# A change to a kernel

A Trainium2 kernel in raw Bass. Each change is traced through the code before it is run; then its result is given, and at the end why.

## The inputs

From the reference program:

~~~python
kernel_name = 'mk_gps_d1_gnn_r8_a1f707'
~~~

The reference program's inputs, by name, type and shape:

~~~text
x: float32 [1250, 512]
src: int32 [40000]
dst: int32 [40000]
edge_attr_20: float32 [40000, 20]
edge_attr_3: float32 [40000, 3]
edge_weight: float32 [40000]
L0_gnn_W_in2f_s: float32 [128, 128]
L0_gnn_W_in2f_v: float32 [128, 128]
L0_gnn_Wf1: float32 [20, 128]
L0_gnn_bf1: float32 [128]
L0_gnn_Wf2: float32 [128, 768]
L0_gnn_bf2: float32 [768]
L0_gnn_W1_s: float32 [256, 128]
L0_gnn_W1_v: float32 [256, 128]
L0_gnn_W2_s: float32 [128, 128]
L0_gnn_W2_v: float32 [128, 128]
L0_mix_Wq: float32 [512, 512]
L0_mix_bq: float32 [512]
L0_mix_Wk: float32 [512, 512]
L0_mix_bk: float32 [512]
L0_mix_Wv: float32 [512, 512]
L0_mix_bv: float32 [512]
L0_mix_Wo: float32 [512, 512]
L0_mix_bo: float32 [512]
L0_mix_gamma: float32 [512]
L0_mix_beta: float32 [512]
L0_ffn_router_w: float32 [8, 512]
L0_ffn_w_gate: float32 [8, 512, 1024]
L0_ffn_w_up: float32 [8, 512, 1024]
L0_ffn_w_down: float32 [8, 1024, 512]
~~~

## The kernel

This version passes the check below. Parts that the changes do not touch are left out, as marked.

~~~python
from contextlib import ExitStack
import concourse.bass as bass
from concourse import mybir
import numpy as np
F32 = mybir.dt.float32
BF16 = mybir.dt.bfloat16
I32 = mybir.dt.int32
U32 = mybir.dt.uint32
ALU = mybir.AluOpType
ACT = mybir.ActivationFunctionType
AX = mybir.AxisListType
P = 128
N, D = 1250, 512
NC_, CR = 10, 125
DJ = D // P
E = 40000
EP, EC = 125, 320
assert EP * EC == E
EF = E // P
# ... lines 20 to 25 left out
GC = FG * QC
NF = -(-NQ // FG)
W = 32
NG = -(-N // P)
TS = P // W
NB = NG * TS
assert N <= W * NB
DIV_S = 16
DIV_M = -(-2 ** DIV_S // NB)
assert N * DIV_M < 2 ** 24 and all((n * DIV_M) >> DIV_S == n // NB for n in range(N))
# ... lines 36 to 43 left out
SCOLS = -(-SMAX // P)
# ... lines 45 to 52 left out
ZI = len(RUNS)
assert all((NB + (q == RUNS[0][1])) * (w // q - 1) + (q == RUNS[0][1]) <= P for w, q in RUNS)
H = 8
EX, HID = 8, 1024
HM = HID // P
BLK = 128
HALF = BLK // 2
NBLK = 2 * N // BLK + 3 * EX + 2
LOG2 = float(np.log(2.0))
Y0 = float(1.0 / np.sqrt(4.0 * np.pi))
Y1 = float(np.sqrt(3.0 / (4.0 * np.pi)))
# ... lines 64 to 69 left out
C_ID, C_TRI, C_IOTA = 0, P, 2 * P
C_REV = C_IOTA + NB
C_ONE = C_REV + EX
C_TILE = C_ONE + P
C_RANK = C_TILE + SCOLS
NKEEP = C_RANK + P
C_TRI2 = NKEEP
C_PICK = C_TRI2 + P
C_REACH = C_PICK + ZI * NB
C_INV = C_REACH + ZI
C_OWN = C_INV + ZI
C_MASK = C_OWN + ZI
# ... lines 82 to 88 stand in the diff
    c[:, C_TRI:C_TRI + P] = np.triu(np.ones((P, P)), 1)
    c[:, C_IOTA:C_IOTA + NB] = np.arange(NB)
    c[:, C_REV:C_REV + EX] = EX - np.arange(EX)
# ... lines 92 to 98 stand in the diff
    pick = c[:, C_PICK:C_REACH].reshape(P, ZI, NB)
    for d, (w, q) in enumerate(RUNS):
        m = w // q - 1
        b, k = p // m, p % m
        used = b < NB
        pick[p[used], d, b[used]] = 1.0
        c[:, C_REACH + d] = np.where(used, (k + 1) * q, 1)
        c[:, C_OWN + d] = np.where(used, -(k + 1), 0)
        c[:, C_INV + d] = 1.0 / q
        c[:, C_MASK + d] = np.full(P, w - 1, np.int32).view(np.float32)
# ... lines 109 to 117 left out
        self.eng, self.sem, self.n = eng, sem, 0
# ... lines 119 to 125 left out
def gps_layer(nc, t, out):
    ctx = ExitStack()
    with ctx:
        def sb(name, shape, dt=F32):
            return ctx.enter_context(nc.sbuf_tensor(name, shape, dt))
        def sem(name):
            return ctx.enter_context(nc.semaphore(name))
# ... lines 133 to 139 stand in the diff
        const = sb("const", [P, NKEEP])
        ident = const[:, C_ID:C_ID + P]
        xrow = sb("xrow", [P, NC_, D])
        stats = sb("stats", [P, NC_, 6])
        mv = sb("mv", [P, NC_, 2])
        rstd = sb("rstd", [P, NC_])
        small = sb("small", [P, 4])
        st_group = sb("st_group", [1, SCOLS * P // (NS // TS), 8], I32)
        scratch = sb("scratch", [P, TS * SCOLS * P])
        st_tile = scratch[0:1, :].bitcast(I32).rearrange("p (s j) -> p s j", j=TS)
        passes = sb("passes", [1, 1], I32)
        perm = sb("perm", [1, NB], I32)
        pair = sb("pair", [P, 2, NC_, 2])
        slot_f = sb("slot_f", [P, 2, NC_])
        slots = sb("slots", [P, 2, NC_], I32)
        tok_b = sb("tok_b", [P, NC_, 2], BF16)
        starts = sb("starts", [1, 2 * EX + 1], I32)
        bias = sb("bias", [P, D])
        wf2 = sb("wf2", [P, D])
# ... lines 159 to 174 left out
        def wait_alone(eng, s, value):
            eng.wait_ge(s, value)
            eng.sem_inc(passed, 1)
# ... lines 178 to 185 left out
        with ExitStack() as inner:
            def sbi(name, shape, dt=F32):
                return inner.enter_context(nc.sbuf_tensor(name, shape, dt))
            to_i = sbi("to_i", [P, EK], I32)
            sconst = sbi("sconst", [P, NCONST - NKEEP])
            at_i = sbi("at_i", [P, EK], I32)
            at_f = sbi("at_f", [P, EK])
            bk = sbi("bk", [P, EK], BF16)
            from_i = sbi("from_i", [P, EK], I32)
# ... lines 195 to 200 left out
            place = sbi("place", [P, EK], I32)
            tri_b, sel_b, col_b = sbi("tri_b", [P, P], BF16), sbi("sel_b", [P, NB], BF16), sbi("col_b", [P, P + NB - 1], BF16)
            cnt_i, nt, off, end = sbi("edges_i", [P, 1], I32), sbi("nt", [P, 1]), sbi("off", [P, 1]), sbi("end", [P, 1])
# ... lines 204 to 206 left out
            tail_i, rest_i, zero_at = sbi("tail_i", [P, ZI], I32), sbi("rest_i", [P, ZI], I32), sbi("zero_at", [P, ZI], I32)
            nrow = sbi("nrow", [P, 3, NB])
            key_row, key, rank = sbi("key_row", [P // 2, NB]), sbi("key", [P // 2, 1]), sbi("rank", [P // 2, 1])
            beats, order = sbi("beats", [P // 2, NB]), sbi("order", [P // 2, NB])
            sorted_ = sbi("sorted", [P // 2, 3, NB])
            ns, ends, first = sbi("ns", [P, NG]), sbi("ends", [P, NG]), sbi("first", [P, NG])
            past, inside = sbi("past", [P, SCOLS, NG]), sbi("inside", [P, SCOLS, NG])
            tile0, tile1 = sbi("tile0", [P, NG, TS]), sbi("tile1", [P, NG, TS])
            spread = sbi("spread", [P, TS, NG])
# ... lines 216 to 222 stand in the diff
            wf1 = sbi("wf1", [P, QC * P])
            fT = sbi("fT", [P, 2, FG, P])
            soft = sbi("soft", [P, 2, QC * P])
            eq = sbi("eq", [P, 2, QC, W])
            rec = sbi("rec", [P, 3, QC, RECW])
            ks = sbi("ks", [P, 2, D])
            x_space = sbi("x_space", [P, DJ * N + NC_ * D])
            xT = x_space[:, 0:DJ * N].rearrange("p (m n) -> p m n", m=DJ)
            xn = x_space[:, DJ * N:].rearrange("p (c d) -> p c d", c=NC_)
            wq, wk, wv, wo = (sbi(n, [P, DJ, D]) for n in ("wq", "wk", "wv", "wo"))
            rows = sbi("rows", [P, 5, D])
# ... lines 234 to 237 left out
            qT = spare[:, 0:DJ * N].rearrange("p (m n) -> p m n", m=DJ)
            ke = spare[:, DJ * N:DJ * N + 2 * D].rearrange("p (a d) -> p a d", a=2)
            kt_ = sbi("kt_", [P, 2, D])
# ... lines 241 to 261 left out
            var_ready, root_done, mean_s, pe_s = (sem(n_) for n_ in ("var_ready", "norm_root", "norm_done", "turned"))
            turned_copied, table_mm, table_copied, table_out = (
                sem("turned_copied"), sem("table_mm"), sem("table_copied"), [sem("table_out0"), sem("table_out1")])
            load_m, load_q, dump_made, zeros_out = sem("load_m"), sem("load_q"), sem("empty_slots"), sem("zero_rows_out")
# ... lines 266 to 297 left out
            def offsets(eng, g):
                if g == 0:
                    eng.wait_ge(tabs_done, 1)
                return {(g, j): v for j, v in enumerate(read_row(eng, perm[0:1, g * TS:(g + 1) * TS], 0, NB - 1))}
            assert PROJ_END <= NQ
            if True:
                @block.sync
                def _(sp):
                    flat = lambda n: t[n].rearrange("p t -> (p t)")
                    main = lambda n: flat(n)[0:P * EF].rearrange("(p t) -> p t", t=EF)
                    last = lambda n: flat(n)[P * EF:E].rearrange("(p t) -> p t", t=1)
# ... lines 309 to 311 left out
                    sp.dma_start(to_i[:ELAST, EF:EK], last("src")).then_inc(load_s, 16)
                    sp.dma_start(sconst[:], t["consts"][:, NKEEP:]).then_inc(load_c, 16)
                    sp.dma_start(const[:], t["consts"][:, 0:NKEEP]).then_inc(load_c, 16)
                    def edges(g):
                        c0, n_ = g * GC, min(GC, EF - g * GC)
                        sp.dma_start(raw[:, g % 2, 0:n_, :], rows_[0:P * EF, :].rearrange("(p t) r -> p t r", t=EF)[:, c0:c0 + n_, :]).then_inc(raw_in[g % 2], 16)
# ... lines 318 to 323 left out
                    for j in range(QC):
                        sp.dma_start(wf1[j * W:j * W + R, j * P:(j + 1) * P], t["L0_gnn_Wf1"]).then_inc(load_f, 16)
                        sp.dma_start(wf1[j * W + RONE:j * W + RONE + 1, j * P:(j + 1) * P], t["bf1"].rearrange("p o -> o p")).then_inc(load_f, 16)
                    sp.dma_start(from_i[:, 0:EF], main("dst")).then_inc(load_e, 16)
                    sp.dma_start(from_i[:ELAST, EF:EK], last("dst")).then_inc(load_e, 16)
# ... lines 329 to 333 left out
                    for u in range(NQ):
# ... lines 335 to 339 left out
                        if u == KEYS_IN:
# ... lines 341 to 343 left out
                            for i, n in enumerate(("bk", "bv", "bo", "gamma", "beta")):
                                sp.dma_start(rows[:, i, :], t[n].to_broadcast([P, D])).then_inc(load_m, 16)
                        if u == ZEROS_OUT:
                            sp.wait_ge(quad_mm, u)
                            sp.dma_start(z_rows[N:N + P, :], zeros[:, 0:D]).then_inc(zeros_out, 16)
                            sp.dma_start(acc[N:N + P, :], zeros[:, 0:D]).then_inc(zeros_out, 16)
                            sp.wait_ge(dump_made, 1)
                            sp.dma_start(slot_list.rearrange("(p b) o -> p (b o)", p=P), dump[:].rearrange("p b o -> p (b o)")).then_inc(zeros_out, 16)
                        if u == QUERIES_IN:
# ... lines 353 to 356 left out
                            sp.dma_start(bias[:], t["bf2"].to_broadcast([P, D])).then_inc(load_w, 16)
# ... lines 358 to 376 left out
                def _(pool):
# ... lines 378 to 392 left out
                    for d, (_, q) in enumerate(RUNS):
                        nc.gpsimd.indirect_dma_start(out=edge_list.rearrange("(g a) r -> g (a r)", a=q),
                                                     out_offset=bass.IndirectOffsetOnAxis(ap=zero_at[:, d:d + 1].bitcast(U32), axis=0),
                                                     in_=zeros[:, 0:q * RECW], in_offset=None, bounds_check=NT * P // q - 1, oob_is_err=False).then_inc(zeroed, 16)
                    for u in range(NQ):
# ... lines 398 to 402 left out
                        for j in range(min(QC, EK - u * QC)):
                            c = u * QC + j
                            n_ = P if c < EF else ELAST
                            nc.gpsimd.indirect_dma_start(
                                out=edge_list, out_offset=bass.IndirectOffsetOnAxis(ap=place[:n_, c:c + 1].bitcast(U32), axis=0),
                                in_=rec[:n_, u % 3, j, :], in_offset=None).then_inc(placed[u % 3], 16)
                @block.tensor
                def _(pe):
                    def quad(u):
# ... lines 412 to 418 left out
                        nc.tensor.matmul(HP[u % 2][:, 0:k_ * P // W], fT[:k_, g % 2, u % FG, :], wf1[:k_, 0:k_ * P // W], start=True, stop=True).then_inc(quad_mm, 1)
# ... lines 420 to 558 left out
                    nc.tensor.matmul(bank[MM][:, 320:321], sconst[:, C_TRI2 - NKEEP:C_TRI2 - NKEEP + P], nt[:], start=True, stop=True).then_inc(once_mm, 1)
# ... lines 560 to 623 left out
                def _(act):
# ... lines 625 to 629 left out
                    def copy_edges(g):
# ... lines 631 to 637 left out
                        nc.scalar.copy(fT[:, g % 2, 0:n_, :], TQ[:, 0:n_ * P].rearrange("p (i e) -> p i e", e=P)).then_inc(f_done, 1)
# ... lines 639 to 656 left out
                    def copy_table(c):
# ... lines 658 to 660 left out
                        nc.scalar.mul(tab[:CR, c % 2, :], bank[2][:CR, :], float(P) ** -0.5).then_inc(table_copied, 1)
# ... lines 662 to 679 left out
                    def copy_o(c):
# ... lines 681 to 685 left out
                        nc.scalar.copy(aoT[:, c % 2, :, :], bank[2][:, 0:DJ * CR].rearrange("p (j n) -> p j n", j=DJ)).then_inc(o_turned, 1)
# ... lines 687 to 691 left out
                    def copy_final(c):
# ... lines 693 to 695 left out
                        nc.scalar.copy(xc[:, c % 2], bank[2][:, 0:DJ * CR].rearrange("p (j n) -> p j n", j=DJ)).then_inc(x_cols, 1)
# ... lines 697 to 700 left out
                    nc.scalar.copy(sel_b[:], sconst[:, C_SEL - NKEEP:C_SEL - NKEEP + NB]).then_inc(cast_s, 1)
                    act.wait_ge(wf1_clear, 1)
                    for k in range(2):
                        z0, z1 = k * RUNS[0][1] * RECW // 2, (k + 1) * RUNS[0][1] * RECW // 2
                        nc.scalar.activation(zeros[:, z0:z1], half[:, 0:1].to_broadcast([P, z1 - z0]), ACT.Copy, scale=0.0).then_inc(zeros_made, 1)
# ... lines 706 to 738 left out
                def _(dve):
# ... lines 740 to 759 left out
                    def equal(u):
# ... lines 761 to 764 left out
                        nc.vector.tensor_tensor(eq[:, u % 2, 0:n_], iota.to_broadcast([P, n_, W]),
                                                at_f[:, u * QC:u * QC + n_].unsqueeze(2).to_broadcast([P, n_, W]), ALU.is_equal).then_inc(eq_done, 1)
                    def record_known(u):
# ... lines 768 to 775 left out
                        nc.vector.tensor_tensor(r[:, :, RO:RDST].rearrange("p j (v w) -> p j v w", v=4),
                                                eq[:, u % 2, 0:n_].unsqueeze(2).to_broadcast([P, n_, 4, W]),
                                                cc[:, u // FG % 2, u % FG * QC:u % FG * QC + n_, :].unsqueeze(3).to_broadcast([P, n_, 4, W]), ALU.mult).then_inc(hot_done, 1)
# ... lines 779 to 785 left out
                    def position(n_, b, c0, c1):
# ... lines 787 to 789 left out
                        nc.vector.copy_predicated(place_f[:, n_ % 2, c0:c1], member[:, b, c0:c1].bitcast(mybir.dt.uint16),
                                                  PB[n_ % RING][:, 0:c1 - c0]).then_inc(pos_read, 1)
                    def ranks():
                        h_ = P // 2
# ... lines 794 to 824 left out
                    def tables_b():
                        for j in range(SCOLS):
                            pick = inside[:, j, :].unsqueeze(1).to_broadcast([P, TS, NG])
# ... lines 828 to 869 left out
                    def normalise(c):
# ... lines 871 to 879 left out
                        for b in range(2):
                            o = bank[b][:CR, :].rearrange("p (g d) -> p g d", g=2)
                            for g in range(2):
                                h = 4 * b + 2 * g
                                ins = nc.vector.tensor_tensor(
                                    ao[:CR, c % 2, h * 64:(h + 2) * 64].rearrange("p (h d) -> p h d", h=2),
                                    o[:, g, 0:P].rearrange("p (h d) -> p h d", h=2),
                                    den[:CR, c % 2, h:h + 2].unsqueeze(2).to_broadcast([CR, 2, 64]), ALU.mult)
# ... lines 888 to 903 left out
                    def keep_folded(n_):
                        dve.wait_ge(once_mm, TABLES + 1 + n_)
                        if n_ == 0:
                            nc.vector.tensor_copy(kt_[:, 0, 0:3 * P], bank[4][:, 0:3 * P])
                            for w, m in ((routw, DJ), (rout_v, 3)):
                                ins = nc.vector.scalar_tensor_tensor(w[:], bank[5][:, 0:EX].unsqueeze(1).to_broadcast([P, m, EX]), -1.0 / D, w[:], ALU.mult, ALU.add)
# ... lines 910 to 924 left out
                    link(nc.vector.tensor_scalar(at_i[:], to_i[:], float(DIV_M), None, ALU.mult))
                    link(nc.vector.tensor_scalar(at_i[:], at_i[:], DIV_S, None, ALU.arith_shift_right))
                    link(nc.vector.scalar_tensor_tensor(bk[:], at_i[:], float(-NB), to_i[:], ALU.mult, ALU.add))
                    link(nc.vector.memset(bk[ELAST:, EF:EK], -1.0))
                    for b in range(NB):
                        nc.vector.tensor_scalar(member[:, b, :], bk[:], float(b), None, ALU.is_equal).then_inc(member_s, 1)
# ... lines 931 to 939 left out
                    link(nc.vector.tensor_scalar(cnt_i[:], cum[:, EK - 1:EK], float(P - 1), None, ALU.add))
# ... lines 941 to 944 left out
                    link(nc.vector.tensor_scalar(off[:], bank[MM][:, 320:321], float(P), float(P), ALU.mult, ALU.add))
                    nc.vector.tensor_tensor(end[:], off[:], cum[:, EK - 1:EK], ALU.add)
                    link(nc.vector.scalar_tensor_tensor(base_i[:], cum[:], off[:, 0:1], col, ALU.add, ALU.subtract))
                    for k, v in enumerate((nt, off, end)):
                        ins = nc.vector.tensor_scalar(diag[:, k, :], const[:P // 2, C_ID:C_ID + NB], v[:P // 2, 0:1], None, ALU.mult)
# ... lines 950 to 954 left out
                    er_ = bank[MM][:, 328 + 2 * NB:328 + 3 * NB].unsqueeze(1).to_broadcast([P, ZI, NB])
                    link(nc.vector.tensor_tensor(picked[:], sconst[:, C_PICK - NKEEP:C_PICK - NKEEP + ZI * NB].rearrange("p (d b) -> p d b", b=NB), er_, ALU.mult))
                    link(nc.vector.tensor_reduce(tail[:], picked[:], AX.X, ALU.add))
                    link(nc.vector.tensor_scalar(tail_i[:], tail[:], -1.0, None, ALU.mult))
                    link(nc.vector.tensor_tensor(rest_i[:], tail_i[:], sconst[:, C_MASK - NKEEP:C_MASK - NKEEP + ZI].bitcast(I32), ALU.bitwise_and))
                    nc.vector.tensor_tensor(no_run[:], rest_i[:], sconst[:, C_REACH - NKEEP:C_REACH - NKEEP + ZI], ALU.is_lt).then_inc(zero_idx, 1)
# ... lines 961 to 965 left out
                    for u in range(1, NQ + 1):
                        if u < NQ:
                            equal(u)
                        if u >= 2:
                            record_known(u - 1)
# ... lines 971 to 977 stand in the diff
                        if u % FG == 2 and u // FG + 1 < NF:
                            weights_b(u // FG + 1)
                        for b in POS_AT.get(u, ()):
                            position(NB + b, b, CC, EK)
                        if u - 1 in POS_AT and u not in POS_AT:
# ... lines 983 to 1009 left out
                        if u == TABS_AT - 1:
                            dve.wait_ge(once_mm, TABLES_A)
                            nc.vector.tensor_copy(st_tile[:, :, TS - 1], TAB[TS - 1][0:1, 0:SCOLS * P])
                            nc.vector.tensor_scalar(st_group[:, :, 0:NS // TS], TAB[TS][0:1, 0:SCOLS * P].rearrange("p (i u) -> p i u", u=NS // TS), float(NG - 1), None, ALU.min)
# ... lines 1014 to 1023 left out
                        if u == KV_END:
                            diagonal()
                            dve.wait_ge(load_w, 16 * (9 + len(ROUT_PARTS)))
                            a, b = float(2 * P) ** -0.5, float(P) ** -0.5
                            nc.vector.tensor_scalar(w1[:, 0, :], w1[:, 0, :], Y0 * a, None, ALU.mult)
                            nc.vector.tensor_scalar(w1[:, 1, :], w1[:, 1, :], a / float(np.sqrt(3.0)), None, ALU.mult)
# ... lines 1030 to 1051 left out
        halves = [w_ctx.enter_context(nc.sbuf_tensor(n_, [P, max(3 * DJ * HID, NG * 8 * P)], F32)) for n_ in ("shared0", "shared")]
        shared0, shared = halves
        wgate, wup, wdown = ([h_[:, i_ * DJ * HID:(i_ + 1) * DJ * HID].rearrange("p (j h) -> p j h", j=nj) for h_ in halves]
                             for i_, nj in enumerate((DJ, DJ, HM)))
        w_in_s = [sem(f"expert_loaded{u}") for u in range(2)]
        w_views = [(wgate, t["L0_ffn_w_gate"].rearrange("e (j p) h -> p (e j) h", p=P), DJ),
                   (wup, t["L0_ffn_w_up"].rearrange("e (j p) h -> p (e j) h", p=P), DJ),
                   (wdown, t["L0_ffn_w_down"].rearrange("e (m p) d -> p (e m) d", p=P), HM)]
        with ExitStack() as agg_ctx:
            agg = shared[:, 0:NG * 8 * P].rearrange("p (g c) -> p g c", g=NG)
            with ExitStack() as edge_ctx:
# ... lines 1063 to 1065 left out
                G = 8
# ... lines 1067 to 1079 left out
                if True:
                    @block.sync
                    def _(sp):
# ... lines 1083 to 1091 left out
                        def fetch(u, tiles):
                            for j in range(TS):
                                sp.dma_start(er[:, u, j, :], edge_list[bass.ds(tiles[j] * P, P), :]).then_inc(rec_in[u], 16)
# ... lines 1095 to 1105 left out
                    def _(pool):
                        n = n_passes(pool)
                        def gather(k):
                            ix = er[:, k // TS, k % TS, RDST:RDST + 1].bitcast(U32)
                            nc.gpsimd.indirect_dma_start(out=gat[:, k % G, :], out_offset=None, in_=table,
                                                         in_offset=bass.IndirectOffsetOnAxis(ap=ix, axis=0)).then_inc(gathered[k % G], 16)
# ... lines 1112 to 1126 left out
                    def _(act):
                        n = n_passes(act)
                        def copy_hidden(u, st):
                            act.wait_ge(turned_h, st + 1)
                            act.wait_ge(w_mm, st * TS + TS)
                            nc.scalar.copy(hT[:, u % 2, :], TP[u % 2][:]).then_inc(h_done, 1)
                        def seed(k, q):
                            if not (isinstance(q, int) and q < TS):
                                act.wait_ge(made, q * 2 - 2 * (TS - 1))
                            nc.scalar.copy(WP[k % TS][:], bias[:]).then_inc(seeded, 1)
                        def store_sums(st, b):
                            act.wait_ge(summed, st + 3)
                            act.wait_ge(sums_read, st + 1)
                            nc.scalar.copy(agg[:, bass.ds(b, 1), :].rearrange("p b c -> p (b c)"), SUMS).then_inc(sums_read, 1)
# ... lines 1141 to 1187 left out
                    def _(pe):
                        n = n_passes(pe)
                        def turn_hidden(u, st, landed):
                            pe.wait_ge(rec_in[u], landed)
                            for j in range(TS):
                                ins = nc.tensor.transpose(TP[u % 2][:, j * P:(j + 1) * P], er[:, u, j, 0:P], ident)
                            ins.then_inc(turned_h, 1)
# ... lines 1195 to 1298 left out
            with ExitStack() as node_ctx:
# ... lines 1300 to 1309 left out
                m1, m2, mx, dd, mneg = (sbn(n_, [P, NC_]) for n_ in ("m1", "m2", "mx", "dd", "mneg"))
# ... lines 1311 to 1337 left out
                if True:
# ... lines 1339 to 1350 left out
                    def _(pe):
# ... lines 1352 to 1378 left out
                        nc.tensor.matmul(bank[5][:, 0:NC_ * EX], const[:CR, C_ONE:C_ONE + P], by_e, start=True, stop=True).then_inc(p_mm2, 1)
                        nc.tensor.matmul(bank[7][:CR, 0:NC_ * EX], const[:CR, C_TRI:C_TRI + CR], by_e, start=True, stop=True).then_inc(p_mm2, 1)
# ... lines 1381 to 1421 left out
                    def _(dve):
# ... lines 1423 to 1431 left out
                        for k in range(2):
                            nc.vector.tensor_copy(pair[:CR, k, :, 0].bitcast(I32), tok[:CR, :])
# ... lines 1434 to 1458 left out
                        R_ = [CR, NC_, EX]
                        rev = const[:CR, C_REV:C_REV + EX].unsqueeze(1).to_broadcast(R_)
                        def first_max(lg_, m, k):
                            link(nc.vector.tensor_reduce(m[:CR, :], lg_, AX.X, ALU.max))
                            link(nc.vector.tensor_tensor(t1[:CR], lg_, m[:CR, :].unsqueeze(2).to_broadcast(R_), ALU.is_equal))
                            link(nc.vector.tensor_tensor(t2[:CR], t1[:CR], rev, ALU.mult))
                            link(nc.vector.tensor_reduce(mx[:CR, :], t2[:CR], AX.X, ALU.max))
                            link(nc.vector.tensor_tensor(oh[:CR, k], t2[:CR], mx[:CR, :].unsqueeze(2).to_broadcast(R_), ALU.is_equal))
                        lg = prod[:CR, 0]
                        link(nc.vector.tensor_tensor(lg, lsum[:CR], x_log[:CR], ALU.add))
                        first_max(lg, m1, 0)
# ... lines 1470 to 1472 left out
                        link(nc.vector.tensor_tensor(dd[:CR], m2[:CR], m1[:CR], ALU.subtract))
# ... lines 1474 to 1478 left out
                        link(nc.vector.tensor_scalar(cnt_i[:], cnt_f[:], 1.0, float(HALF - 1), ALU.max, ALU.add))
# ... lines 1480 to 1499 left out
                        each = lambda a: a.unsqueeze(1).to_broadcast(R_)
                        link(nc.vector.tensor_tensor(pos[:CR], pos[:CR], each(before[:CR, 0:NC_ * EX:NC_]), ALU.subtract))
                        nc.vector.scalar_tensor_tensor(pos_2[:CR], each(off_e[:CR, :]), float(BLK), pos[:CR], ALU.mult, ALU.add)
# ... lines 1503 to 1505 left out
                        link(nc.vector.scalar_tensor_tensor(pos[:CR], t2[:CR], float(HALF), pos_2[:CR], ALU.mult, ALU.add))
                        link(nc.vector.tensor_tensor(prod[:CR], oh[:CR], pos[:CR].unsqueeze(1).to_broadcast([CR, 2, NC_, EX]), ALU.mult))
                        link(nc.vector.tensor_reduce(slot_f[:CR], prod[:CR], AX.X, ALU.add))
                        nc.vector.tensor_copy(slots[:CR], slot_f[:CR])
                        dve.wait_ge(e_done, 1)
                        link(nc.vector.tensor_scalar(mx[:CR], dd[:CR], 1.0, None, ALU.add))
                        link(nc.vector.reciprocal(pair[:CR, 0, :, 1], mx[:CR]))
                        nc.vector.tensor_tensor(pair[:CR, 1, :, 1], dd[:CR], pair[:CR, 0, :, 1], ALU.mult).then_inc(routed, 1)
        with ExitStack() as inner:
            def sbi(name, shape, dt=F32):
# ... lines 1516 to 1524 stand in the diff
            zN = sbi("zN", [P, DJ, BLK])
            sg = sbi("sg", [P, 2, D])
            hid = sbi("hid", [P, 2, D])
# ... lines 1528 to 1544 stand in the diff
                    return eng.value_load(starts[0:1, LAST_RUN:LAST_RUN + 1], min_val=LAST_RUN, max_val=NBLK)
                @block.sync
                def _(sp):
                    sp.wait_ge(z_in, 32)
                    sp.wait_ge(x2_done, NC_)
                    for c in range(NC_):
# ... lines 1551 to 1553 left out
                    with sp.Fori(0, EX // 2 - 1) as e2:
                        for u in range(2):
                            end = sp.value_load(starts[0:1, bass.ds(e2 * 4 + (2 * u + 2), 1)], min_val=1, max_val=NBLK)
                            wait_alone(sp, y_mm, end)
                            for w, view, nj in w_views:
                                sp.dma_start(w[u][:, :, :], view[:, bass.ds((e2 * 2 + (u + 2)) * nj, nj), :]).then_inc(w_in_s[u], 16)
                    sp.wait_ge(last_in, 16)
                    flat = lambda a: a.rearrange("n d -> (n d)").rearrange("(a b) -> a b", a=80)
                    sp.dma_start(flat(out), flat(acc[0:N, :])).then_inc(stored, 16)
                    sp.wait_ge(stored, 16)
                @block.gpsimd
                def _(pool):
                    nb = n_blocks(pool)
                    pool.sem_inc(turned, 1)
                    def enter(n0, n1):
                        for n_ in range(n0, n1):
                            k, c = n_ // NC_, n_ % NC_
                            nc.gpsimd.indirect_dma_start(
                                out=slot_list, out_offset=bass.IndirectOffsetOnAxis(ap=slots[:CR, k, c:c + 1].bitcast(U32), axis=0),
                                in_=pair[:CR, k, c, :], in_offset=None).then_inc(y_out, 16)
                    def gather(ix):
                        nc.gpsimd.indirect_dma_start(out=zb[:], out_offset=None, in_=z_rows,
                                                     in_offset=bass.IndirectOffsetOnAxis(ap=ix.bitcast(U32), axis=0)).then_inc(z_in, 16)
                    def give(waited):
                        wait_alone(pool, gated, waited)
                        nc.gpsimd.indirect_dma_start(out=acc, out_offset=bass.IndirectOffsetOnAxis(ap=to[:, 0:1].bitcast(U32), axis=0),
                                                     in_=yo[:], in_offset=None, compute_op=ALU.add).then_inc(y_out, 16)
                    pool.wait_ge(routed, PAIRS)
                    enter(0, 2)
                    for u in range(ZB):
                        pool.wait_ge(z_out[u], 16 * len(range(u, NC_, ZB)))
                    pool.wait_ge(ids_found, 1)
                    gather(first_ids[:, 0:1])
                    enter(2, 6)
# ... lines 1588 to 1613 stand in the diff
                def _(pe):
                    def first_tokens(n_):
                        for c in range(NC_):
# ... lines 1617 to 1623 stand in the diff
                    first_tokens(1)
# ... lines 1625 to 1641 stand in the diff
                                                           start=(m == 0), stop=(m == HM - 1), skip_group_check=True)
# ... lines 1643 to 1660 stand in the diff
                    def beside(u):
                        return [(0, HALF, u), (HALF, BLK, 1 - u)]
                    pe.wait_ge(z_in, 16)
# ... lines 1664 to 1669 stand in the diff
                        for u in range(2):
                            run_blocks(at[2 * u], at[2 * u + 1], alone(u))
                            wait_alone(pe, w_in_s[1 - u], e2 * 48 + 48 * (u + 1))
                            run_blocks(at[2 * u + 1], at[2 * u + 2], beside(u))
                    at = read_row(pe, starts[0:1, LAST_RUN - 3:LAST_RUN + 1], 0, NBLK)
                    run_blocks(at[0], at[1], alone(0))
# ... lines 1676 to 1678 left out
                @block.scalar
                def _(act):
                    nb = n_blocks(act)
                    act.wait_ge(z_done, NC_)
                    nc.scalar.activation(rstd[:CR, :], rstd[:CR, :], ACT.Silu)
                    act.sem_inc(y_bank, 1)
# ... lines 1685 to 1694 stand in the diff
                        act.wait_ge(gated, b)
                        nc.scalar.copy(yraw[:], bank[4][:]).then_inc(y_bank, 1)
                        gated_rows(b)
                @block.vector
                def _(dve):
                    nb = n_blocks(dve)
                    def copy_turned(blocks):
                        dve.wait_ge(turned, blocks)
                        nc.vector.tensor_copy(zT[:], zN[:]).then_inc(zt_done, 1)
                    def turn(landed):
                        dve.wait_ge(z_in, landed)
                        for i in range(BLK // W):
                            for q in range(P // W):
                                ins = nc.vector.transpose(zN[q * W:(q + 1) * W, :, i * W:(i + 1) * W],
                                                          zb[i * W:(i + 1) * W, :].rearrange("t (j p) -> t j p", j=DJ)[:, :, q * W:(q + 1) * W])
                        ins.then_inc(turned, 1)
                    def picks(n_):
# ... lines 1712 to 1718 stand in the diff
                        link(nc.vector.tensor_tensor(rank_in[:CR, n_], near[:CR, 0], near[:CR, 1], ALU.add))
                    link = dve_chain.on(dve)
                    link(nc.vector.tensor_scalar(slot_f[:CR], slot_f[:CR], 1.0, None, ALU.add))
                    in_block(0)
                    picks(0)
                    link(nc.vector.tensor_scalar(slot_f[:CR], slot_f[:CR], -float(BLK), 0.0, ALU.add, ALU.max))
                    in_block(1)
                    def read_ids(n_):
                        dve.wait_ge(ids_mm, n_ + 1)
# ... lines 1728 to 1734 stand in the diff
                        dve.wait_ge(y_bank, b + 2)
                        dve.wait_ge(y_out, b * 16 + LISTED)
                        dve.wait_ge(to_in, b * 16 + 16)
                        nc.vector.tensor_scalar(yo[:], yraw[:], to[:, 1:2], None, ALU.mult).then_inc(gated, 1)
                    def block_(b, last):
# ... lines 1740 to 1767 stand in the diff
def kernel(**inputs):
    import concourse.bacc as bacc
    from concourse.bass_utils import run_bass_kernel_spmd
    a = {k: np.asarray(v) for k, v in inputs.items()}
    f32 = a["edge_weight"].dtype
    records = np.concatenate([a["edge_attr_20"], a["edge_weight"][:, None], np.zeros((E, 3), f32), a["edge_attr_3"],
                              np.zeros((E, REC - RY - 3), f32)], axis=1)
    four = lambda w: np.ascontiguousarray(np.stack([w[:, 0, :, 0], w[:, 1, :, 0], w[:, 1, :, 1], w[:, 0, :, 1]], axis=1).reshape(w.shape[0], D))
    host = {
        "consts": constants(), "x": a["x"], "records": records.reshape(EP, EC, REC),
        "src": a["src"].reshape(EP, EC), "dst": a["dst"].reshape(EP, EC),
        "token_cols": np.ascontiguousarray(np.arange(N, dtype=np.int32).reshape(NC_, CR).T),
        "bf1": a["L0_gnn_bf1"].reshape(P, 1), "bf2": four(a["L0_gnn_bf2"][:4 * P].reshape(1, 2, P, 2)),
        "wf2": four(a["L0_gnn_Wf2"][:, :4 * P].reshape(P, 2, P, 2)),
        "w1s": np.ascontiguousarray(a["L0_gnn_W1_s"].reshape(P, 2, P)), "w1v": np.ascontiguousarray(a["L0_gnn_W1_v"].reshape(P, 2, P)),
        "routw": np.ascontiguousarray(a["L0_ffn_router_w"].T.reshape(DJ, P, EX).transpose(1, 0, 2)),
        "wq": _by_component(a["L0_mix_Wq"]), "wk": _by_component(a["L0_mix_Wk"]), "wv": _by_component(a["L0_mix_Wv"]),
        "wo": np.ascontiguousarray(a["L0_mix_Wo"].reshape(DJ, P, D).transpose(1, 0, 2)),
        "bq": np.ascontiguousarray(a["L0_mix_bq"].reshape(DJ, P).T),
    }
    for n in ("bk", "bv", "bo", "gamma", "beta"):
        host[n] = a["L0_mix_" + n].reshape(1, D)
# ... lines 1790 to 1794 left out
    for n, v in host.items():
        v = np.ascontiguousarray(v)
        arrays[f"in_{n}"] = v
        aps[n] = nc.dram_tensor(f"in_{n}", v.shape, mybir.dt.from_np(v.dtype), kind="ExternalInput").ap()
    out = nc.dram_tensor("out_x", (N, D), F32, kind="ExternalOutput").ap()
# ... lines 1800 to 1802 left out
~~~

## The check

Each version is built for the chip and then run in the instruction-level simulator with its race detector on. The run must end, and the outputs must be finite and agree with the reference within bounds. A version can fail by a data race, a semaphore race, a deadlock, NaN or inf, wrong values, a read of memory that it has not written, or a refusal by the build. The simulator fills memory that was never written with NaN and refuses most reads of bytes that still belong to an earlier tile. The race detector takes semaphore waits and drains, with what follows from them, as order. Queue order serves between TensorE's matmuls and transposes, except in the row-tile case below; on another engine it does not order a compute instruction's write after an earlier compute instruction's read, whatever the distance. It also counts as data races, when nothing orders them, two engines on one PSUM bank and 32-partition quadrant, reads included; two matmuls from different row tiles of one tiling mode into one bank and quadrant; and two Pool instructions in which different Q7 cores both read or both write the same 16 partitions, the cores being counted from each operand's start partition. A wait on an engine's compute instruction covers its earlier compute instructions. Most reads of SBUF or PSUM bytes last written under another tensor's name are refused, padding included.

## Change 1, to the kernel above

~~~diff
--- before.py
+++ after.py
@@ -82,7 +82,7 @@
 C_SEL = C_MASK + ZI
 C_COL = C_SEL + NB
 C_DUMP = C_COL + P + NB - 1
-NCONST = C_DUMP + NBLK + 1
+NCONST = C_DUMP + NBLK + 3
 def constants():
     c = np.zeros((P, NCONST), np.float32)
     c[:, C_ID:C_ID + P] = np.eye(P)
@@ -92,7 +92,7 @@
     c[:, C_ONE:C_ONE + P] = 1.0
     c[:, C_TILE:C_RANK] = np.arange(P)[:, None] + P * np.arange(SCOLS)
     c[:, C_RANK:NKEEP] = 1 + np.arange(P)
-    c[:, C_DUMP:] = N + np.arange(P * (NBLK + 1)).reshape(P, NBLK + 1) % P
+    c[:, C_DUMP:] = N + np.arange(P * (NBLK + 3)).reshape(P, NBLK + 3) % P
     half = np.triu(np.ones((P // 2, P // 2)), 1)
     c[:P // 2, C_TRI2:C_TRI2 + P // 2] = c[P // 2:, C_TRI2 + P // 2:C_TRI2 + P] = half
     p = np.arange(P)
@@ -133,7 +133,7 @@
         table = nc.dram_tensor("node_table", (N, D), F32, kind="Internal").ap()
         edge_list = nc.dram_tensor("edge_list", (NT * P, RECW), F32, kind="Internal").ap()
         z_rows = nc.dram_tensor("z_rows", (N + P, D), F32, kind="Internal").ap()
-        slot_list = nc.dram_tensor("slot_list", ((NBLK + 1) * BLK, 2), F32, kind="Internal").ap()
+        slot_list = nc.dram_tensor("slot_list", ((NBLK + 3) * BLK, 2), F32, kind="Internal").ap()
         acc = nc.dram_tensor("out_sums", (N + P, D), F32, kind="Internal").ap()
         psum = ctx.enter_context(nc.psum_tensor("psum", [P, 8 * 512], F32))
         bank = [psum[:, i * 512:(i + 1) * 512] for i in range(8)]
@@ -216,7 +216,7 @@
             tb = sbi("tb", [P, TS + 1, SCOLS])
             t_lo, t_hi = sbi("t_lo", [P, SCOLS, TS]), sbi("t_hi", [P, SCOLS, TS])
             half = sbi("half", [P, 1])
-            dump = sbi("dump", [P, NBLK + 1, 2])
+            dump = sbi("dump", [P, NBLK + 3, 2])
             raw = sbi("raw", [P, 2, GC, REC])
             rsq, rn, rc = sbi("rsq", [P, GC, 3]), sbi("rn", [P, 2, GC]), sbi("rc", [P, GC])
             cc = sbi("cc", [P, 2, GC, TS])
@@ -971,7 +971,7 @@
                             record_hidden(u - 1)
                         if u == 1:
                             link(nc.vector.memset(dump[:], 0.0))
-                            nc.vector.tensor_copy(dump[:, :, 0].bitcast(I32), sconst[:, C_DUMP - NKEEP:C_DUMP - NKEEP + NBLK + 1]).then_inc(dump_made, 1)
+                            nc.vector.tensor_copy(dump[:, :, 0].bitcast(I32), sconst[:, C_DUMP - NKEEP:C_DUMP - NKEEP + NBLK + 3]).then_inc(dump_made, 1)
                             weights_a(1)
                         if u % FG == 0 and u // FG + 1 < NF:
                             weights_a(u // FG + 1)
@@ -1516,9 +1516,9 @@
                 return inner.enter_context(nc.sbuf_tensor(name, shape, dt))
             ids = sbi("ids", [P, 2])
             to = sbi("to", [P, 2])
-            first_ids = sbi("first_ids", [P, 2], I32)
+            first_ids = sbi("first_ids", [P, 3], I32)
             near = sbi("near", [P, 2, NC_])
-            rank_in = sbi("rank_in", [P, 2, NC_])
+            rank_in = sbi("rank_in", [P, 3, NC_])
             pick = sbi("pick", [P, 2, NC_, P], BF16)
             zb = sbi("zb", [P, D])
             zT = sbi("zT", [P, DJ, BLK])
@@ -1528,17 +1528,19 @@
             hidT = sbi("hidT", [P, HM, BLK])
             yo = sbi("yo", [P, D])
             yraw = sbi("yraw", [P, D])
-            sums_in, last_to = sbi("sums_in", [P, D]), sbi("last_to", [P, 2])
+            sums_in = sbi("sums_in", [P, D])
             last_in, last_out = sem("last_sums_loaded"), sem("last_rows_out")
-            ids_in, z_in, turned, zt_done, gu_mm, silu_done, hid_done, hid_turned, hid_copied, y_mm, y_bank, y_out = (sem(n_) for n_ in (
-                "ids_loaded", "tokens_gathered", "tokens_turned", "tokens_copied", "gate_up_mm", "silu_done", "hidden_done", "hidden_turned_b", "hidden_copied_b",
+            ids_in, z_in, turned, zt_done, gu_mm, silu_done, hid_done, hid_turned, y_mm, y_bank, y_out = (sem(n_) for n_ in (
+                "ids_loaded", "tokens_gathered", "tokens_turned", "tokens_copied", "gate_up_mm", "silu_done", "hidden_done", "hidden_turned_b",
                 "down_mm", "down_bank", "down_added"))
             LISTED = 16 * 2 * NC_
-            gated, hid_first, first_turned = sem("gated"), sem("hidden_first"), sem("hidden_first_turned")
+            gated = sem("gated")
             picked_s, ids_mm, ids_found, to_in, stored = (sem(n_) for n_ in (
                 "first_tokens_picked", "first_tokens_mm", "first_tokens_found", "targets_loaded", "stored"))
             if True:
-                GATE, UP, Y, TURNED = (bank[0], bank[2]), (bank[1], bank[3]), bank[4], (bank[7], bank[5])
+                GATE, UP, Y = (bank[0], bank[2]), ((bank[1],), (bank[3], bank[5])), bank[4]
+                PIECES = ([(0, D)], [(0, D // 2), (D // 2, D)])
+                READY = {0: 1, HM // 2: 2, HM // 2 + HM // 4: 3}
                 LAST_RUN = 2 * EX - 1
                 def n_blocks(eng):
                     eng.wait_ge(routed, STARTS)
@@ -1588,26 +1590,29 @@
                     pool.wait_ge(ids_found, 2)
                     pool.wait_ge(turned, 2)
                     gather(first_ids[:, 1:2])
-                    enter(6, 2 * NC_)
+                    enter(6, 10)
+                    pool.wait_ge(ids_found, 3)
+                    pool.wait_ge(turned, 3)
+                    gather(first_ids[:, 2:3])
+                    enter(10, 2 * NC_)
                     pool.wait_ge(y_out, LISTED)
+                    pool.dma_start(to[:], slot_list[0:BLK, :]).then_inc(to_in, 16)
+                    pool.wait_ge(to_in, 16)
                     pool.wait_ge(acc_in, 16 * NC_)
-                    with pool.Fori(2, nb + 1) as b:
-                        wait_alone(pool, turned, b + 1)
-                        pool.dma_start(ids[:], slot_list[bass.ds(b * BLK, BLK), :]).then_inc(ids_in, 16)
-                        wait_alone(pool, y_out, b * 16 + (LISTED - 32))
-                        pool.dma_start(to[:], slot_list[bass.ds(b * BLK - 2 * BLK, BLK), :]).then_inc(to_in, 16)
-                        wait_alone(pool, ids_in, b * 16 - 16)
+                    with pool.Fori(1, nb) as b:
+                        give(b + 1)
+                        wait_alone(pool, turned, b + 3)
+                        pool.dma_start(ids[:], slot_list[bass.ds(b * BLK + 2 * BLK, BLK), :]).then_inc(ids_in, 16)
+                        wait_alone(pool, y_out, b * 16 + LISTED)
+                        pool.dma_start(to[:], slot_list[bass.ds(b * BLK, BLK), :]).then_inc(to_in, 16)
+                        wait_alone(pool, ids_in, b * 16)
                         gather(ids[:, 0:1])
-                        wait_alone(pool, to_in, b * 16 - 16)
-                        give(b)
-                    pool.dma_start(last_to[:], slot_list[bass.ds(nb * BLK - BLK, BLK), :]).then_inc(to_in, 16)
-                    wait_alone(pool, to_in, nb * 16)
-                    wait_alone(pool, y_out, nb * 16 + (LISTED - 16))
+                        wait_alone(pool, to_in, b * 16 + 16)
                     nc.gpsimd.indirect_dma_start(out=sums_in[:], out_offset=None, in_=acc,
-                                                 in_offset=bass.IndirectOffsetOnAxis(ap=last_to[:, 0:1].bitcast(U32), axis=0)).then_inc(last_in, 16)
+                                                 in_offset=bass.IndirectOffsetOnAxis(ap=to[:, 0:1].bitcast(U32), axis=0)).then_inc(last_in, 16)
                     wait_alone(pool, gated, nb + 1)
                     pool.wait_ge(stored, 16)
-                    nc.gpsimd.indirect_dma_start(out=out, out_offset=bass.IndirectOffsetOnAxis(ap=last_to[:, 0:1].bitcast(U32), axis=0),
+                    nc.gpsimd.indirect_dma_start(out=out, out_offset=bass.IndirectOffsetOnAxis(ap=to[:, 0:1].bitcast(U32), axis=0),
                                                  in_=yo[:], in_offset=None, bounds_check=N - 1, oob_is_err=False).then_inc(last_out, 16)
                     pool.wait_ge(last_out, 16)
                 @block.tensor
@@ -1617,7 +1622,7 @@
                             if c % (NC_ // 2) == 0:
                                 pe.wait_ge(picked_s, 2 * n_ + 1 + c // (NC_ // 2))
                             for k in range(2):
-                                ins = nc.tensor.matmul(bank[5 + n_][:, 0:1], pick[:CR, n_, c, :], tok_b[:CR, c, k:k + 1],
+                                ins = nc.tensor.matmul(bank[5 + n_][:, 0:1], pick[:CR, n_ % 2, c, :], tok_b[:CR, c, k:k + 1],
                                                        start=(c == 0 and k == 0), stop=(c == NC_ - 1 and k == 1))
                         ins.then_inc(ids_mm, 1)
                     first_tokens(0)
@@ -1625,17 +1630,12 @@
                     pe.wait_ge(routed, STARTS)
                     def run_blocks(first, end, parts):
                         with pe.Fori(first, end) as b:
-                            def hidden(dest, w, h_):
+                            def hidden(dest, w, h_, lo_c, hi_c):
                                 for j in range(DJ):
                                     for lo, hi, u in parts:
-                                        ins = nc.tensor.matmul(dest[lo:hi, :], zT[:, j, lo:hi], w[u][:, j, h_ * D:(h_ + 1) * D],
+                                        ins = nc.tensor.matmul(dest[lo:hi, 0:hi_c - lo_c], zT[:, j, lo:hi], w[u][:, j, h_ * D + lo_c:h_ * D + hi_c],
                                                                start=(j == 0), stop=(j == DJ - 1), skip_group_check=True)
                                 ins.then_inc(gu_mm, 1)
-                            def turn_hidden(h_):
-                                pe.wait_ge(hid_done, b + 1)
-                                for q in range(DJ):
-                                    ins = nc.tensor.transpose(TURNED[h_][:, q * BLK:(q + 1) * BLK], hid[:, h_, q * P:(q + 1) * P], ident)
-                                ins.then_inc(hid_turned, 1)
                             def down(m):
                                 for lo, hi, u in parts:
                                     ins = nc.tensor.matmul(Y[lo:hi, :], hidT[:, m, lo:hi], wdown[u][:, m, :],
@@ -1643,18 +1643,14 @@
                                 if m == HM - 1:
                                     ins.then_inc(y_mm, 1)
                             pe.wait_ge(zt_done, b + 1)
-                            hidden(GATE[0], wgate, 0)
-                            hidden(UP[0], wup, 0)
-                            hidden(GATE[1], wgate, 1)
-                            hidden(UP[1], wup, 1)
-                            pe.wait_ge(first_turned, b + 1)
+                            for h_ in range(2):
+                                hidden(GATE[h_], wgate, h_, 0, D)
+                                for q_, (c0, c1) in enumerate(PIECES[h_]):
+                                    hidden(UP[h_][q_], wup, h_, c0, c1)
                             pe.wait_ge(y_bank, b + 1)
-                            for m in range(HM // 2 - 1):
-                                down(m)
-                            turn_hidden(1)
-                            down(HM // 2 - 1)
-                            pe.wait_ge(hid_copied, b + 1)
-                            for m in range(HM // 2, HM):
+                            for m in range(HM):
+                                if m in READY:
+                                    pe.wait_ge(hid_turned, b * len(READY) + READY[m])
                                 down(m)
                     def alone(u):
                         return [(0, BLK, u)]
@@ -1664,6 +1660,7 @@
                     for j in range(DJ):
                         ins = nc.tensor.transpose(Y[:, j * BLK:(j + 1) * BLK], zb[:, j * P:(j + 1) * P], ident)
                     ins.then_inc(turned, 1)
+                    first_tokens(2)
                     pe.wait_ge(w_in_s[0], 48)
                     with pe.Fori(0, EX // 2 - 1) as e2:
                         at = read_row(pe, starts[0:1, bass.ds(e2 * 4, 5)], 0, NBLK)
@@ -1685,10 +1682,8 @@
                     act.sem_inc(gated, 1)
                     def gated_rows(b):
                         for h_ in range(2):
-                            act.wait_ge(gu_mm, b * 4 + (2 * h_ + 1))
+                            act.wait_ge(gu_mm, b * 5 + (2 * h_ + 1))
                             nc.scalar.activation(sg[:, h_, :], GATE[h_][:], ACT.Silu).then_inc(silu_done, 1)
-                        act.wait_ge(hid_turned, b + 1)
-                        nc.scalar.copy(hidT[:, DJ:HM, :], TURNED[1][:].rearrange("p (q n) -> p q n", q=DJ)).then_inc(hid_copied, 1)
                     gated_rows(0)
                     with act.Fori(1, nb) as b:
                         act.wait_ge(y_mm, b)
@@ -1712,7 +1707,7 @@
                         for h_ in range(2):
                             c0, c1 = h_ * NC_ // 2, (h_ + 1) * NC_ // 2
                             R_ = [CR, c1 - c0, P]
-                            nc.vector.tensor_tensor(pick[:CR, n_, c0:c1, :], const[:CR, C_RANK:C_RANK + P].unsqueeze(1).to_broadcast(R_),
+                            nc.vector.tensor_tensor(pick[:CR, n_ % 2, c0:c1, :], const[:CR, C_RANK:C_RANK + P].unsqueeze(1).to_broadcast(R_),
                                                     rank_in[:CR, n_, c0:c1].unsqueeze(2).to_broadcast(R_), ALU.is_equal).then_inc(picked_s, 1)
                     def in_block(n_):
                         link(nc.vector.scalar_tensor_tensor(near[:CR], slot_f[:CR], float(BLK), slot_f[:CR], ALU.is_le, ALU.mult))
@@ -1728,7 +1723,10 @@
                         nc.vector.tensor_copy(first_ids[:, n_:n_ + 1], bank[5 + n_][:, 0:1]).then_inc(ids_found, 1)
                     read_ids(0)
                     picks(1)
+                    link(nc.vector.tensor_scalar(slot_f[:CR], slot_f[:CR], -float(BLK), 0.0, ALU.add, ALU.max))
+                    in_block(2)
                     read_ids(1)
+                    picks(2)
                     dve.wait_ge(turned, 2)
                     nc.vector.tensor_copy(zT[:], Y[:].rearrange("p (j n) -> p j n", j=DJ)).then_inc(zt_done, 1)
                     def gate(b):
@@ -1740,28 +1738,28 @@
                         if last is not None:
                             gate(last)
                         dve.wait_ge(zt_done, b + 1)
+                        turn(b * 16 + 32)
+                        if last is None:
+                            read_ids(2)
                         for h_ in range(2):
                             dve.wait_ge(silu_done, b * 2 + (h_ + 1))
-                            dve.wait_ge(gu_mm, b * 4 + (2 * h_ + 2))
-                            ins = nc.vector.tensor_tensor(hid[:, h_, :], sg[:, h_, :], UP[h_][:], ALU.mult)
-                            if h_ == 0:
-                                ins.then_inc(hid_first, 1)
-                                dve.wait_ge(hid_first, b + 1)
+                            for q_, (c0, c1) in enumerate(PIECES[h_]):
+                                dve.wait_ge(gu_mm, b * 5 + (2 * h_ + q_ + 2))
+                                nc.vector.tensor_tensor(hid[:, h_, c0:c1], sg[:, h_, c0:c1], UP[h_][q_][:, 0:c1 - c0], ALU.mult).then_inc(hid_done, 1)
+                                dve.wait_ge(hid_done, b * len(READY) + (h_ + q_ + 1))
+                                m0, m1 = h_ * DJ + c0 // P, h_ * DJ + c1 // P
                                 for i in range(BLK // W):
                                     for q in range(P // W):
-                                        ins = nc.vector.transpose(hidT[q * W:(q + 1) * W, 0:DJ, i * W:(i + 1) * W],
-                                                                  hid[i * W:(i + 1) * W, 0, :].rearrange("t (j p) -> t j p", j=DJ)[:, :, q * W:(q + 1) * W])
-                                ins.then_inc(first_turned, 1)
-                            else:
-                                ins.then_inc(hid_done, 1)
-                        turn(b * 16 + 32)
+                                        ins = nc.vector.transpose(hidT[q * W:(q + 1) * W, m0:m1, i * W:(i + 1) * W],
+                                                                  hid[i * W:(i + 1) * W, h_, c0:c1].rearrange("t (j p) -> t j p", j=m1 - m0)[:, :, q * W:(q + 1) * W])
+                                ins.then_inc(hid_turned, 1)
                         copy_turned(b + 3)
                     block_(0, None)
                     with dve.Fori(1, nb) as b:
                         block_(b, b - 1)
                     dve.wait_ge(last_in, 16)
                     dve.wait_ge(y_mm, nb)
-                    nc.vector.scalar_tensor_tensor(yo[:], bank[4][:], last_to[:, 1:2], sums_in[:], ALU.mult, ALU.add).then_inc(gated, 1)
+                    nc.vector.scalar_tensor_tensor(yo[:], bank[4][:], to[:, 1:2], sums_in[:], ALU.mult, ALU.add).then_inc(gated, 1)
         blocks.close()
 def _by_component(w):
     return np.ascontiguousarray(np.stack([w[:P]] + [w[P + i::3] for i in range(3)], axis=1))
~~~

### Trace

1. Hunks in order.
- `NCONST`, `C_DUMP`, `slot_list`, `dump` and its copy: `NBLK + 1` becomes `NBLK + 3`.
- `first_ids` [P,3], `rank_in` [P,3,NC_]; `last_to`, `hid_copied`, `hid_first`, `first_turned` removed.
- Banks: `UP = ((bank[1],), (bank[3], bank[5]))`; `TURNED` removed; `PIECES`, `READY` new.
- Pool: a third gather from `first_ids[:, 2:3]`; `to` block 0 loaded before the loop; loop `Fori(1, nb)` with `give` first; the tail uses `to`.
- PE: `pick` slot `n_ % 2`; five `gu_mm` increments per block; waits on `hid_turned`; `first_tokens(2)` into bank[7].
- ACT: `gu_mm` waits at `b * 5`; the `hidT` copy removed.
- DVE: `picks(2)`, `in_block(2)`, `read_ids(2)`; `turn` moved to the top of `block_`; all of `hidT` made by DVE transposes.

2. Sizes. NBLK = 2500 // 128 + 24 + 2 = 45, so 48 blocks. `dump` [128,48,2] gives 96 floats per partition, and `slot_list` as `(p b) o` gives 48·2. The dump target of flat row r is N + r % 128, distinct within a block. The highest read is block b+2 ≤ nb+1 ≤ 46, below 48. SBUF growth is tens of bytes, partly offset by `last_to` leaving.

3. Is `pick` slot 0 overwritten under its reader? `picks(2)` writes `pick[:CR, 0]`, last read by `first_tokens(0)`. It follows `read_ids(1)` with `dve.wait_ge(ids_mm, 2)`, which covers both earlier matmul groups. `first_tokens(2)` waits `picked_s` ≥ 5 at c=0 and ≥ 6 at c=5; `picks(2)` supplies increments 5 and 6. Ordered both ways.

4. `rank_in[:, 2]` and `slot_f`. The new `tensor_scalar` and `in_block(2)` go through `link`. `read_ids(1)` stands between the linked write of `rank_in[:CR, 2]` and `picks(2)`. The body of `link` is left out; the printed use `in_block(0)`, `picks(0)` treats it as completing before the next instruction. The last readers of `near` and `slot_f` are linked instructions of `in_block(1)`.

5. bank[7]. `first_tokens(2)` writes `bank[7][:, 0:1]` with `start` on the first matmul. `read_ids(2)` waits `ids_mm` ≥ 3. No later PE write hits bank[7]. The earlier reader of bank[7] belongs to the routing phase, whose lines are left out; `pe.wait_ge(routed, STARTS)` and the `picked_s` waits on later DVE instructions precede this write.

6. bank[5] as `UP[1][1]`. Block 0 writes it after `pe.wait_ge(zt_done, 1)`, incremented by a DVE copy issued after `read_ids(0)`, so that read is covered. Block b+1 writes banks 1, 3, 5 after `zt_done` ≥ b+2, from `copy_turned(b + 3)`, which follows the three multiplies of block b. GATE banks are covered through `silu_done`, on which those multiplies waited.

7. `gu_mm` counts. Block b gives 5b+1 GATE0, +2 UP0, +3 GATE1, +4 UP1 columns 0:256, +5 columns 256:512. ACT waits 5b+1, 5b+3. DVE waits 5b+2, 5b+4, 5b+5. All match. At 5b+4 DVE reads bank[3] while PE writes bank[5] and ACT has finished bank[2] (`silu_done` ≥ 2b+2). Different banks, so no collision of the kind that the Trainium skill's "PSUM — Partial Sum Buffer" describes. Shapes: output [128,256], moving 256 columns, one PSUM input per multiply.

8. `hidT`. Pieces write m = 0:4, 4:6, 6:8, each after its own `hid_done` wait 3b+1, 3b+2, 3b+3. `READY` is {0:1, 4:2, 6:3}, so PE waits `hid_turned` 3b+1, 3b+2, 3b+3 before m = 0, 4, 6. Overwriting in block b+1 needs `gu_mm` ≥ 5(b+1)+2, a matmul issued after the downs of block b; the Trainium skill's "TensorE: Matmul & The Clock Gate" states that matmuls end in program order. `hid` is rewritten after PE passed `hid_turned` 3b+3. `sg` is rewritten after ACT waits `y_mm` ≥ b. With `hid_copied` gone nothing else waited on it.

9. Moved `turn(b * 16 + 32)`. It writes `zN`, read by the previous `copy_turned`; `dve.wait_ge(zt_done, b + 1)` stands directly above. `turned`: 1 from Pool, 2 from the PE transposes, b+3 from `turn` in block b. `copy_turned(b + 3)` overwrites `zT` after `turned` ≥ b+3, which completes after the DVE waited `gu_mm`? The waits at 5b+5 are issued before the copy on the same queue, so all `hidden` matmuls of block b are finished.

10. `zb` gathers. Gather 0 → `z_in` 16; gather 1 after `turned` ≥ 2 → 32; gather 2 after `ids_found` ≥ 3 and `turned` ≥ 3 → 48; loop trip b gathers block b+2 after `turned` ≥ b+3 → 48+16b. DVE block b needs 16b+32: b=0 32, b=1 48, b=2 64 from trip 1, b=nb−1 needs 16nb+16 from trip nb−2. Each gather is issued only after the previous one was consumed, so one is in flight per wait. The final gather (trip nb−1) is unread. `ids` is reloaded in trip b after `turned` ≥ b+3, which follows `z_in` ≥ 16b+32, the gather that read `ids` in trip b−1.

11. Can the start hang? DVE block 0: `turn(32)`, then `read_ids(2)` needs `ids_mm` 3, which needs only `picks(2)` and `z_in` ≥ 16. Pool then passes 3 and 3, enters the rest, loads `to` (`to_in` 16). DVE block 1: `gate(0)` needs `y_bank` 2, `y_out` LISTED = 320, `to_in` 16, all reachable. `gated` becomes 2; `give(2)` issues; `turn(48)` gives `turned` 4 = b+3 for trip 1. Pool waits `y_out` 336, its own scatter, loads `to` block 1 (`to_in` 32), and `gate(1)` needs `y_out` 336 and `to_in` 32. The cycle closes in every trip; trip nb−1 needs `gated` nb from `gate(nb−2)` and `turned` nb+2 from block nb−1.

12. `to`. `gate(b−1)` reads it, `give(b + 1)` waits `gated` and reads it as offsets, and the reload waits `y_out` ≥ 16b+LISTED, that scatter's completion. So `give` in trip b pairs `yo` of block b−1 with `to` of block b−1. `yo` is rewritten by `gate(b)` after the same `y_out` value. `y_out` has one scatter in flight after the total 320 is awaited. `to_in` likewise has one load in flight.

13. Tail. The old `wait_alone(pool, y_out, nb * 16 + (LISTED - 16))` is removed; trip nb−1 waits `y_out` ≥ 16(nb−1)+LISTED, the same value, and `to_in` ≥ 16nb. The `sums_in` gather follows both. The final DVE write of `yo` and read of `to` follow `last_in` ≥ 16. nb is at least 20, so the loop runs.

14. Weighing. No step produced a fault; counts, banks and indices agree. The riskiest new accesses are the reload of `to`, closed by `wait_alone(pool, y_out, b * 16 + LISTED)`, and the rewrite of `pick` slot 0, closed by `dve.wait_ge(ids_mm, n_ + 1)`. Remaining doubt lies in left-out lines (`link`). The version is expected to pass.

Verdict before the run: it passes the check (chance of passing: 80 in 100).

### Result

The version passed the check. It also gave the right result on a Trainium2 chip.

## Why change 1 passed

A near version failed with a data race:

~~~text
PsumBankConflict: PSUM bank conflict (core 0): DVE READ(psum) and the earlier PE WRITE(psum) both use PSUM bank 3, partitions 0-31, and nothing orders them: the earlier instruction is PE instruction #3053 and engine DVE is only synchronized with PE instructions through #3049.
Prior Instruction I-10062 :  PE Matmult out=[dt.float32@psum_set+1792:[[4096, 128], [1, 256]]] in=[dt.float32@shared0_set+7936:[[12288, 128], [1, 256]], dt.float32@zT_set+384:[[512, 128], [1, 128]]] start_tensor_calc=False stop_tensor_calc=True tile_size=(128, 128) tile_position=(0, 0)  update:S[gate_up_mm]++1
[cut]
~~~

From that version to this one:

~~~diff
--- before.py
+++ after.py
@@ -1539,5 +1539,5 @@
                 "first_tokens_picked", "first_tokens_mm", "first_tokens_found", "targets_loaded", "stored"))
             if True:
-                GATE, UP, Y = (bank[0], bank[2]), (bank[1], bank[3]), bank[4]
+                GATE, UP, Y = (bank[0], bank[2]), ((bank[1],), (bank[3], bank[5])), bank[4]
                 PIECES = ([(0, D)], [(0, D // 2), (D // 2, D)])
                 READY = {0: 1, HM // 2: 2, HM // 2 + HM // 4: 3}
@@ -1634,5 +1634,5 @@
                                 for j in range(DJ):
                                     for lo, hi, u in parts:
-                                        ins = nc.tensor.matmul(dest[lo:hi, lo_c:hi_c], zT[:, j, lo:hi], w[u][:, j, h_ * D + lo_c:h_ * D + hi_c],
+                                        ins = nc.tensor.matmul(dest[lo:hi, 0:hi_c - lo_c], zT[:, j, lo:hi], w[u][:, j, h_ * D + lo_c:h_ * D + hi_c],
                                                                start=(j == 0), stop=(j == DJ - 1), skip_group_check=True)
                                 ins.then_inc(gu_mm, 1)
@@ -1646,6 +1646,6 @@
                             for h_ in range(2):
                                 hidden(GATE[h_], wgate, h_, 0, D)
-                                for c0, c1 in PIECES[h_]:
-                                    hidden(UP[h_], wup, h_, c0, c1)
+                                for q_, (c0, c1) in enumerate(PIECES[h_]):
+                                    hidden(UP[h_][q_], wup, h_, c0, c1)
                             pe.wait_ge(y_bank, b + 1)
                             for m in range(HM):
@@ -1746,5 +1746,5 @@
                             for q_, (c0, c1) in enumerate(PIECES[h_]):
                                 dve.wait_ge(gu_mm, b * 5 + (2 * h_ + q_ + 2))
-                                nc.vector.tensor_tensor(hid[:, h_, c0:c1], sg[:, h_, c0:c1], UP[h_][:, c0:c1], ALU.mult).then_inc(hid_done, 1)
+                                nc.vector.tensor_tensor(hid[:, h_, c0:c1], sg[:, h_, c0:c1], UP[h_][q_][:, 0:c1 - c0], ALU.mult).then_inc(hid_done, 1)
                                 dve.wait_ge(hid_done, b * len(READY) + (h_ + q_ + 1))
                                 m0, m1 = h_ * DJ + c0 // P, h_ * DJ + c1 // P
~~~

The change splits the second up projection into column pieces 0:256 and 256:512, so that DVE can multiply the first while PE computes the second. DVE waits only `dve.wait_ge(gu_mm, b * 5 + (2 * h_ + q_ + 2))`, which is 5b+4 for the first piece; the matmuls that bring 5b+5 (four in an `alone` block, eight in a `beside` block) are not covered.

In the near version both pieces went to `UP[h_]`, bank[3]. The message shows a 256-column PE write at `psum_set+1792` = 3·512 + 256, the upper half of bank 3, with `stop_tensor_calc=True` and `gate_up_mm` incremented: the last matmul of the second piece. DVE was synchronized through #3049 and this write is #3053, four later. The DVE read is cut from the message; the one printed DVE read of bank[3] that waits for no more than 5b+4 is the multiply of `UP[h_][:, c0:c1]` on columns 0:256.

The rule, from the message and the Trainium skill's "PSUM — Partial Sum Buffer": two engines on one bank and quadrant collide even at disjoint columns. The near version on a chip: not run.

`((bank[1],), (bank[3], bank[5]))` with `dest[lo:hi, 0:hi_c - lo_c]` sends the second piece to bank[5], so nothing writes bank[3] after 5b+4. The next block's writes wait on `pe.wait_ge(zt_done, b + 1)`, raised after the multiplies. Before the change DVE read bank[3] only after its whole group.

The trace in hindsight. Step 7 decided it: at 5b+4 DVE reads bank[3] while PE writes bank[5]; step 6 closed the reuse of bank[5]. Step 4 rested on the left-out body of `link`, step 5 on the left-out reader of bank[7] in the routing phase, and step 13's lower bound on nb on the left-out `starts` computation. The pass settles these three doubts for the check's inputs, and the chip run gave the right result.

To carry over. When a matmul output is split into column pieces so that DVE or ACT reads one piece while PE writes the next, check that each piece has its own PSUM bank, since disjoint columns of one bank and quadrant still collide. Check also which wait covers the last reader of the bank newly taken.
